# A change to a kernel

A Trainium2 kernel in raw Bass. Each change is traced through the code before it is run; then its result is given, and at the end why.

## The inputs

The reference program's inputs, by name, type and shape:

~~~text
x: float32 [3125, 256]
src: int32 [50000]
dst: int32 [50000]
edge_weight: float32 [50000]
L0_gnn_W_self: float32 [256, 256]
L0_gnn_W_neigh: float32 [256, 256]
L0_gnn_bias: float32 [256]
L0_ffn_ln_w: float32 [256]
L0_ffn_ln_b: float32 [256]
L0_ffn_W: float32 [256, 256]
L0_ffn_b: float32 [256]
~~~

## The kernel

This version passes the check below. Parts that the changes do not touch are left out, as marked.

~~~python
from contextlib import ExitStack
import concourse.bass as bass
from concourse import mybir
F32 = mybir.dt.float32
F16 = mybir.dt.float16
I32 = mybir.dt.int32
ALU = mybir.AluOpType
ACT = mybir.ActivationFunctionType
AX_X = mybir.AxisListType.X
def gnn_ffn_kernel(nc, x, src, dst, edge_weight, w_self, w_neigh, gnn_bias, ln_w, ln_b, w_ffn, b_ffn, out):
    N, C = x.shape
    E = src.shape[0]
    STEPS = 30
    LN_EPS = 1e-5
    EPS_WSUM = 1e-8
    EPS_NORM = 1e-12
    Y_SCALE = 100.0
    P = 112
    PJ = P // 4
    NT = -(-N // P)
    KC = C // 128
    GT = 4
    NG = NT // GT
    B = GT * P
    PA = 96
    PB = N // NT
    REST = N - PB * NT
    W = 64
    W_SHIFT = 6
    EG = 256
    RQ = 98
    GROUPS = 2 * RQ
    LAST = E - (GROUPS - 1) * EG
    SPAN = 3200
    SHIFT = 0.25
    RING = 28
    RG = RING // 2
    SEG = 4
    SEGS = RING // SEG
    BODIES = GROUPS // RG
    assert GT == 4 and NG == 7 and SPAN >= N + W and SPAN >= NT * P and NT == NG * GT and C == 256 and 0 < LAST <= EG
    assert GROUPS % RG == 0 and RING % SEG == 0 and 1 << W_SHIFT == W and PA < PB == P - 1 and NT == 2 * BODIES
    ln1_dram = nc.dram_tensor("ln1_scratch", [NT * P, C], F32, kind="Internal").ap()
    with ExitStack() as ctx:
        def sb(name, shape, dt=F32):
            return ctx.enter_context(nc.sbuf_tensor(name, shape, dt))
        def sem(name):
            return ctx.enter_context(nc.semaphore(name))
        x_sb = sb("x_sb", [P, NT, C])
        y_sb = sb("y_sb", [P, NT, C])
        work_all = sb("work", [128, NT, C])
        work = work_all[0:P, :, :]
        gath = sb("gath", [128, RING, C])
        row_slot = sb("row_slot", [P, 2, C])
        lnT = sb("lnT", [128, 2, KC, P])
        numT = sb("numT", [128, KC, SPAN])
        iota_f = sb("iota_f", [128, SPAN])
        parts = work_all[:, :, :].rearrange("p t c -> p (t c)").bitcast(F16).rearrange("p (m t c) -> p m t c", m=2, t=NT)
        hot = sb("hot", [P, 2, 2, 128], F16)
        node_id = sb("node_id", [P, NT])
        srcF = sb("srcF", [128, BODIES + 1])
        src_col = sb("src_col", [128, 1])
        gath_flat = gath[:, :, :].rearrange("p r c -> p (r c)")
        uT = gath_flat[:, 0:2 * KC * B].rearrange("p (r k n) -> p r k n", r=2, k=KC)
        sqT = gath_flat[:, 2 * KC * B:4 * KC * B].rearrange("p (r k n) -> p r k n", r=2, k=KC)
# ... lines 66 to 121 left out
        ps = ctx.enter_context(nc.psum_tensor("ps", [128, 8, 512], F32))
        psA = ps[:, 0:3, :]
        psB = ps[:, 3:8, :]
        psZ = ps[:, 0:4, :]
        ps_src = ps[0:P, 2, 0:128]
        psD = ps[:, 7, 0:C]
        psF = ps[:, 4:6, :]
        psS = ps[:, 6, 0:128]
# ... lines 130 to 146 left out
        s_ln1v = sem("ln1_last_group_made")
        s_ln1w = sem("ln1_in_dram")
        s_wTt = sem("weights_transposed")
        s_wTe = sem("weights_evicted")
        s_fold = sem("weights_folded")
        s_bff = sem("ffn_bias_product")
        s_row = sem("row_slot_filled")
        s_xT = sem("ln1_transposed")
        s_xTe = sem("ln1T_evicted")
        s_self = sem("self_product")
        s_selfe = sem("self_summed")
        s_idx = sem("indices_ready")
# ... lines 159 to 163 left out
        s_high1 = sem("ln1_high_parts")
        s_low1 = sem("ln1_low_parts")
        s_col = sem("dense_source_column_ready")
        s_sbc = sem("dense_sources_spread")
        s_hot = sem("dense_onehot_ready")
        s_dense = sem("dense_chunk_product")
        s_filled = sem("dense_slot_filled")
        s_win = sem("window_product")
        s_num = sem("window_added")
# ... lines 173 to 210 left out
        s_zr = sem("last_product_rows")
        s_res = sem("result_ready")
        s_out = sem("out_written")
        block = ctx.enter_context(nc.Block())
        K_LAST = STEPS * NG
        K_END = K_LAST + NG
        UNROLL = 2 * NG
        FOLDED = KC + 3 + 4 * KC
        LEAD = 2
        FIRST_STEPS = 5
        HALF = (0, 1)
        BANK = (0, 4, 0, 4, 0, 4, 4)
        NA = 5
        BIAS_AT = (3, 4, 5, 6, K_LAST - 5, K_LAST - 3, K_LAST - 1)
        LASTG = (REST - 1) // GT
        def rows_of(g):
            return slice(g * GT, (g + 1) * GT)
        def row_blocks(dram):
            return dram[0:PB * NT, :].rearrange("(p t) c -> p t c", t=NT)
        def last_partition(dram):
            return dram[PB * NT:N, :].rearrange("(a t) c -> a t c", a=1)
        def ffn_slots(slot, eng, layer_step=None):
            if layer_step:
                for g in range(FIRST_STEPS):
                    layer_step(g)
            for q in range(NG + 1):
                slot(q, q)
                if layer_step and FIRST_STEPS + q < NG + LEAD:
                    layer_step(FIRST_STEPS + q)
            with eng.Fori(0, (STEPS - 2) // 2) as it:
                for i in range(NG + 1, NG + 1 + UNROLL):
                    slot(it * UNROLL + i, i)
            for q in range(K_LAST - NG + 1, K_END):
                slot(q, q)
        def lagged(q, d):
            return not isinstance(q, int) or 0 <= q - d < K_LAST
        def wait_block(eng, s, q, d):
            if not isinstance(q, int) or q - d >= 0:
                eng.wait_ge(s, q - d + 1 if isinstance(q, int) else q + (1 - d))
        def adds_squares(i):
            return i % UNROLL in (1, 3, 5, 7, 9, 11, 13)
        def adds_silu(i):
            return i % UNROLL in (2, 6, 10)
        def halves(g):
            return [(0, 2), (2, GT)] if g in HALF else [(0, GT)]
        def neigh_bank(t):
            return BANK[t // GT] + t % GT
        def stats_of(r, row):
            return stats[:, r, :].rearrange("p (b y) -> p b y", y=32)[:, :, row]
        RUNS = [(0, BODIES - 1, 2), (BODIES - 1, BODIES, 2)]
        DENSE = 4
        TRANSPOSE_AT, PRODUCT_AT, SUM_AT = (2, 9), (4, 11), (5, 12)
        def load_edges(eng, table, tile, s):
            full = table[0:RQ * EG].rearrange("(r k) -> r k", k=EG)
            eng.dma_start(tile[0:RQ, 0, :], full).then_inc(s, 16)
            rest = table[RQ * EG:(GROUPS - 1) * EG].rearrange("(r k) -> r k", k=EG)
            eng.dma_start(tile[0:PA, 1, :], rest[0:PA, :]).then_inc(s, 16)
            eng.dma_start(tile[PA:RQ - 1, 1, :], rest[PA:RQ - 1, :]).then_inc(s, 16)
            tail = table[(GROUPS - 1) * EG:E].rearrange("(a k) -> a k", a=1)
            eng.dma_start(tile[RQ - 1:RQ, 1, 0:LAST], tail).then_inc(s, 16)
        def fill_edges(eng, table, tile, s):
            fill = table[E - (EG - LAST):E].rearrange("(a k) -> a k", a=1)
            eng.dma_start(tile[RQ - 1:RQ, 1, LAST:EG], fill).then_inc(s, 16)
        @block.sync
        def _(sp):
            for g in range(NG):
                sp.dma_start(x_sb[0:PA, rows_of(g), :], row_blocks(x)[0:PA, rows_of(g), :]).then_inc(s_x[g], 16)
            load_edges(sp, dst, small_i, s_dst)
            fill_edges(sp, dst, small_i, s_dst)
            sp.wait_ge(s_dve, 1)
            load_edges(sp, edge_weight, rows_w, s_wts)
            for m, w in enumerate((w_self, w_neigh, w_ffn)):
                sp.dma_start(w_raw[:, m, :, :], w.rearrange("(k p) c -> p k c", p=128)).then_inc(s_par, 16)
            sp.dma_start(lnw_bc[:], ln_w.rearrange("(a c) -> a c", a=1).broadcast_to([128, C])).then_inc(s_par, 16)
            sp.dma_start(bias_bc[:], gnn_bias.rearrange("(a c) -> a c", a=1).broadcast_to([P, C])).then_inc(s_par, 16)
            sp.dma_start(bff_bc[:], b_ffn.rearrange("(a c) -> a c", a=1).broadcast_to([P, C])).then_inc(s_par, 16)
            sp.dma_start(lnb_col[:], ln_b.rearrange("(k p) -> p k", p=128), allow_slow_non_contiguous=True).then_inc(s_par, 16)
            sp.dma_start(bff_col[:], b_ffn.rearrange("(k p) -> p k", p=128), allow_slow_non_contiguous=True).then_inc(s_par, 16)
            ln1_out = ln1_dram.rearrange("(p t) c -> p t c", t=NT)
            for g in range(NG):
                if g < NA:
                    sp.wait_ge(s_ln1, (g + 1) * GT)
                else:
                    sp.wait_ge(s_ln1v, (g - NA + 1) * GT)
                sp.dma_start(ln1_out[:, rows_of(g), :], y_sb[:, rows_of(g), :]).then_inc(s_ln1w, 16)
            for g in range(NG):
                sp.wait_ge(s_res, 2 * g + 2)
                sp.dma_start(row_blocks(out)[0:PA, rows_of(g), :], x_sb[0:PA, rows_of(g), :]).then_inc(s_out, 16)
                sp.dma_start(row_blocks(out)[PA:PB, rows_of(g), :], x_sb[PA:PB, rows_of(g), :]).then_inc(s_out, 16)
                if g == LASTG:
                    sp.dma_start(last_partition(out), x_sb[PB:P, 0:REST, :]).then_inc(s_out, 16)
            sp.wait_ge(s_out, 16 * (2 * NG + 1))
            sp.wait_ge(s_ln1w, 16 * NG)
        @block.gpsimd
        def _(pool):
            nc.gpsimd.memset(ident[:], 0.0).then_inc(s_pool, 1)
            pool.wait_ge(s_pool, 1)
            nc.gpsimd.affine_select(out=ident[:], in_=ident[:], compare_op=ALU.not_equal, fill=1.0, base=0,
                                    pattern=[[-1, 128]], channel_multiplier=1).then_inc(s_ident, 1)
# ... lines 310 to 317 left out
            for g in range(NG):
# ... lines 319 to 324 left out
                nc.gpsimd.tensor_scalar(shift[:, rows], sd[:, rows], -1.0, SHIFT, ALU.mult, ALU.add).then_inc(s_rec, 1)
            pool.wait_ge(s_ln1w, 16 * NG)
            def gather(r, signal):
                nc.gpsimd.indirect_dma_start(
                    out=gath[:, r, :], out_offset=None, in_=ln1_dram[:, :],
                    in_offset=bass.IndirectOffsetOnAxis(ap=idx[:, r:r + 1], axis=0)).then_inc(signal, 16)
            pool.wait_ge(s_idx, DENSE // SEG + 1)
            gather(DENSE, s_g[DENSE])
            with pool.Fori(0, BODIES) as i:
                for seg in range(SEGS):
                    pool.wait_ge(s_idx, i * SEGS + (seg + 1))
                    pool.sem_inc(s_go, 1)
                    for r in range(seg * SEG, (seg + 1) * SEG):
                        if r != DENSE:
                            gather(r, s_g[r])
            def layer_step(g):
# ... lines 341 to 353 left out
            def bias_residual(g):
                pool.wait_ge(s_first, g + 1)
                nc.gpsimd.tensor_tensor(x_sb[:, rows_of(g), :], x_sb[:, rows_of(g), :],
                                        bff_bc[:, :].unsqueeze(1).broadcast_to([P, GT, C]), ALU.add).then_inc(s_xb, 1)
            def add_silu(q, i):
                if adds_silu(i - 1):
                    for c in range(KC):
                        wait_block(pool, s_silu[c], q, 1)
                    wait_block(pool, s_sum2, q, 4)
                    nc.gpsimd.tensor_tensor(pair[:, :], sT[:, (i - 1) % NG, 0, :], sT[:, (i - 1) % NG, 1, :], ALU.add).then_inc(s_sp, 1)
                else:
                    pool.sem_inc(s_sp, 1)
            def rstd_of(q, i, b, r):
                wait_block(pool, s_sumT, q, b)
                wait_block(pool, s_m2, q, b)
                nc.gpsimd.tensor_tensor(vstep[:, r, :], stats_of(r, 16), mean2[:, r, :], ALU.subtract).then_inc(s_v, 1)
                wait_block(pool, s_v, q, b)
                wait_block(pool, s_fac, q, b + 2)
                nc.gpsimd.tensor_tensor(rstep[:, r, :], vstep[:, r, :], mhalf[:, :], ALU.pow).then_inc(s_rs, 1)
            def low_part(q, b, g):
                wait_block(pool, s_hn, q, b)
                wait_block(pool, s_hi, q, b)
                nc.gpsimd.tensor_tensor(loT[:, g, :, :], hnT[:, g, :, :], hiT[:, g, :, :], ALU.subtract).then_inc(s_lo, 1)
            def slot(q, i):
                if isinstance(q, int) and q in BIAS_AT:
                    bias_residual(BIAS_AT.index(q))
                if lagged(q, 1):
                    add_silu(q, i)
                if lagged(q, 2):
                    rstd_of(q, i, 2, (i - 2) % 2)
                if lagged(q, 4):
                    low_part(q, 4, (i - 4) % NG)
            pool.wait_ge(s_cst, 3)
            ffn_slots(slot, pool, layer_step)
        @block.scalar
        def _(act):
            act.dma_start(x_sb[PB:P, 0:REST, :], last_partition(x)).then_inc(s_xe, 16)
            for g in range(NG):
                if g == LASTG:
                    load_edges(act, src, src_i, s_src)
                    fill_edges(act, src, src_i, s_src)
                    act.wait_ge(s_touch, 2)
                act.dma_start(x_sb[PA:PB, rows_of(g), :], row_blocks(x)[PA:PB, rows_of(g), :]).then_inc(s_x[g], 16)
            for g in range(NA):
                act.wait_ge(s_rec, g + 1)
                for t in range(g * GT, (g + 1) * GT):
                    nc.scalar.activation(y_sb[:, t, :], x_sb[:, t, :], ACT.Identity, bias=shift[:, t:t + 1],
                                         scale=rstd[:, t:t + 1]).then_inc(s_ln1, 1)
            act.wait_ge(s_pad, 1)
            nc.scalar.copy(numT[:, :, :].rearrange("p k n -> p (k n)"),
                           zero_col[:, 0:1].broadcast_to([128, KC * SPAN])).then_inc(s_num, 1)
            for g in range(NG):
                if g >= NA:
                    act.wait_ge(s_ln1v, (g - NA + 1) * GT)
                else:
                    act.wait_ge(s_ln1, (g + 1) * GT)
                nc.scalar.copy(parts[0:P, 0, rows_of(g), :], y_sb[:, rows_of(g), :]).then_inc(s_high1, 1)
            for m in range(4):
                act.wait_ge(s_wTt, m + 1)
                nc.scalar.copy(neighT[:, :, 0:C] if m == 1 else wT_all[:, m, :, :], psB[:, m % 2, 0:KC * C].rearrange("p (k c) -> p k c", k=KC)).then_inc(s_wTe, 1)
            act.wait_ge(s_touch, 1)
            nc.scalar.activation(touched[:], touch[:], ACT.Silu)
            act.wait_ge(s_ln1v, (NG - NA) * GT)
            act.wait_ge(s_srcF, 2)
            act.wait_ge(s_g[DENSE], 16)
            act.sem_inc(s_filled, 1)
            for first, end, tiles in RUNS:
                with act.Fori(first, end) as i:
                    if end < BODIES:
                        nc.scalar.copy(src_col[:, :], srcF[:, bass.ds(i + 2, 1)]).then_inc(s_col, 1)
                    for u in range(tiles):
                        nc.scalar.copy(row_slot[:, u, :], y_sb[:, bass.ds(i * 2 + u, 1), :].rearrange("p a c -> p (a c)")).then_inc(s_row, 1)
                        act.wait_ge(s_xT, i * 2 + (u + 1))
                        nc.scalar.copy(lnT[:, u, :, :], psA[:, u, 0:KC * P].rearrange("p (k n) -> p k n", k=KC)).then_inc(s_xTe, 1)
                    if end < BODIES:
                        act.wait_ge(s_dense, i * RG + (RG + 1))
                        nc.scalar.copy(gath[:, DENSE, :], psD).then_inc(s_filled, 1)
            def squares(g):
                for t in range(g * GT, (g + 1) * GT):
                    act.wait_ge(s_gsum, t + 1)
                    nc.scalar.activation(work[:, t, :], y_sb[:, t, :], ACT.Square, accum_out=ssq[:, t:t + 1]).then_inc(s_ss, 1)
            def first_rows(g):
                act.wait_ge(s_shift, g + 1)
                for t in range(g * GT, (g + 1) * GT):
                    ins = nc.scalar.activation(y_sb[:, t, :], x_sb[:, t, :], ACT.Identity, bias=shift[:, t:t + 1],
                                               scale=rstd[:, t:t + 1])
                ins.then_inc(s_first, 1)
            def layer_step(g):
                if g < NG:
                    squares(g)
                if g >= LEAD:
                    first_rows(g - LEAD)
            def tanh_chunk(q, i, c):
                wait_block(act, s_z[c], q, 0)
                first = isinstance(q, int) and q < NG
                nc.scalar.activation(uT[:, i % 2, c, :], psZ[:, (i % 2) * KC + c, 0:B], ACT.Tanh,
                                     bias=zero_col[:, 0:1] if first else bcol[:, c:c + 1],
                                     scale=1.0 / Y_SCALE).then_inc(s_tanh[c], 1)
            def silu_chunk(q, i, c):
                wait_block(act, s_u, q, 1)
                if c == 0:
                    wait_block(act, s_hi, q, NG + 1)
                    if isinstance(q, int) and q == 1:
                        act.wait_ge(s_np, NT)
                first = isinstance(q, int) and q - 1 < NG
                nc.scalar.activation(sT[:, (i - 1) % NG, c, :], uT[:, (i - 1) % 2, c, :], ACT.Silu,
                                     bias=zero_col[:, 0:1] if first else bcol[:, c:c + 1],
                                     scale=1.0 / Y_SCALE).then_inc(s_silu[c], 1)
            def square_rows(q, i):
                for c in range(KC):
                    wait_block(act, s_silu[c], q, 1)
                wait_block(act, s_sum2, q, 3)
                if adds_squares(i - 1):
                    wait_block(act, s_sqp, q, 3)
                    if isinstance(q, int) and q == 2:
                        act.wait_ge(s_gsum, NT)
                    nc.scalar.activation(psQ, sT[:, (i - 1) % NG, 1, :], ACT.Square)
                    nc.scalar.activation(sqT[:, (i - 1) % 2, 0, :], sT[:, (i - 1) % NG, 0, :], ACT.Square).then_inc(s_sq, 1)
                else:
                    nc.scalar.activation(sqT[:, (i - 1) % 2, :, :], sT[:, (i - 1) % NG, :, :], ACT.Square).then_inc(s_sq, 1)
            def square_means(q, i, b, r):
                wait_block(act, s_sumT, q, b)
                wait_block(act, s_v, q, b + 2)
                if adds_squares(i - b):
                    nc.scalar.activation(mean2[:, r, :], stats_of(r, 0), ACT.Square).then_inc(s_m2, 1)
                else:
                    nc.scalar.activation(mean2[:, r, :], stats_of(r, 0), ACT.Square).then_inc(s_m0, 1)
                    if isinstance(q, int):
                        act.wait_ge(s_m0, (q - b) // 2 + 1)
                    else:
                        act.wait_ge(s_m0, q // 2 + (1 - b // 2))
                    nc.scalar.activation(mean2[:, r, :], mean2[:, r, :], ACT.Identity, bias=neg_eps[:, 0:1]).then_inc(s_m2, 1)
            def slot(q, i):
                if lagged(q, 0):
                    tanh_chunk(q, i, 0)
                    tanh_chunk(q, i, 1)
                if lagged(q, 1):
                    silu_chunk(q, i, 0)
                    silu_chunk(q, i, 1)
                if lagged(q, 2):
                    square_means(q, i, 2, (i - 2) % 2)
                if lagged(q, 1):
                    square_rows(q, i)
            ffn_slots(slot, act, layer_step)
        @block.vector
        def _(dve):
# ... lines 500 to 527 left out
            def x_stats(g):
                tiles = range(g * GT, (g + 1) * GT)
                dve.wait_ge(s_x[g], 32)
                if g == 0:
                    dve.wait_ge(s_xe, 16)
                for t in tiles:
                    nc.vector.bn_stats(st[:, t, :], x_sb[:, t, :]).then_inc(s_stat0, 1)
                dve.wait_ge(s_stat0, g * 2 * GT + GT)
                for t in tiles:
                    nc.vector.bn_aggr(mv[:, t, :], st[:, t, :]).then_inc(s_stat0, 1)
                dve.wait_ge(s_stat0, (g + 1) * 2 * GT)
                nc.vector.tensor_scalar(var[:, rows_of(g)], mv[:, rows_of(g), 1], LN_EPS, None, ALU.add).then_inc(s_var, 1)
            per = GROUPS * 2
            x_stats(0)
            for g in range(NG):
                if g + 1 < NG:
                    x_stats(g + 1)
                if g >= NA:
                    dve.wait_ge(s_rec, g + 1)
                    for t in range(g * GT, (g + 1) * GT):
                        nc.vector.tensor_scalar(y_sb[:, t, :], x_sb[:, t, :], rstd[:, t:t + 1], shift[:, t:t + 1],
                                                ALU.mult, ALU.add).then_inc(s_ln1v, 1)
                if g == 3:
                    dve.wait_ge(s_src, 80)
                    nc.vector.tensor_copy(rows_s[0:RQ, :, :], src_i[0:RQ, :, :]).then_inc(s_idxE, 1)
                if g == 4:
                    dve.wait_ge(s_idxT, 1)
                    nc.vector.tensor_copy(srcT[:, 0:per].rearrange("p (g h) -> p h g", h=2),
                                          psA[:, 0, 0:per].rearrange("p (h g) -> p h g", h=2)).then_inc(s_idxE, 1)
                    nc.vector.memset(srcF[:, BODIES:BODIES + 1], 0.0).then_inc(s_srcF, 1)
                    nc.vector.tensor_copy(srcF[:, 0:BODIES], psA[:, 0, 0:GROUPS].rearrange("p (i j) -> p j i", j=RG)[:, DENSE // 2, :]).then_inc(s_srcF, 1)
                if g == 5:
                    dve.wait_ge(s_idxE, 3)
# ... lines 561 to 564 left out
            nc.vector.tensor_copy(dstT[:, 0:GROUPS, :].rearrange("p g h -> p h g"),
                                  psA[:, 1, 0:per].rearrange("p (h g) -> p h g", h=2)).then_inc(s_tabE, 1)
            dve.wait_ge(s_tabT, 2)
            nc.vector.tensor_copy(tab[:, :, :].rearrange("p g a -> p a g"), psB[0:1, 0, 0:2 * GROUPS].rearrange("p (a g) -> p a g", a=2)).then_inc(s_tabE, 1)
            dve.wait_ge(s_tabT, 3)
            nc.vector.tensor_copy(wT[:, 0:GROUPS, :].rearrange("p g h -> p h g"),
                                  psB[:, 1, 0:per].rearrange("p (h g) -> p h g", h=2)).then_inc(s_tabE, 1)
            dve.wait_ge(s_tabE, 11)
            dve.wait_ge(s_par, 8 * 16)
            for k in range(KC):
                nc.vector.tensor_tensor(w_fold[:, k, :], w_raw[:, 2, k, :], lnw_bc[:, :], ALU.mult).then_inc(s_fold, 1)
            nc.vector.tensor_reduce(rowsum[:, 0:2, :], w_raw[:, 0:2, :, :], AX_X, ALU.add).then_inc(s_fold, 1)
            dve.wait_ge(s_fold, KC + 1)
            nc.vector.tensor_reduce(rowsum[:, 2, :], w_fold[:, :, :], AX_X, ALU.add).then_inc(s_fold, 1)
            dve.wait_ge(s_fold, KC + 2)
            nc.vector.tensor_scalar(rowmean[:, :, :], rowsum[:, :, :], 1.0 / C, None, ALU.mult).then_inc(s_fold, 1)
            dve.wait_ge(s_fold, KC + 3)
            for m in range(2):
                for k in range(KC):
                    nc.vector.tensor_scalar(w_raw[:, m, k, :], w_raw[:, m, k, :], rowmean[:, m, k:k + 1], None,
                                            ALU.subtract).then_inc(s_fold, 1)
            for k in range(KC):
                nc.vector.tensor_scalar(w_fold[:, k, :], w_fold[:, k, :], rowmean[:, 2, k:k + 1], Y_SCALE,
                                        ALU.subtract, ALU.mult).then_inc(s_fold, 1)
            for k in range(KC):
                nc.vector.tensor_copy(lnb_mat[:, k, :], lnb_col[:, k:k + 1].broadcast_to([128, P])).then_inc(s_fold, 1)
            dve.wait_ge(s_wTe, 4)
            nc.vector.tensor_copy(w16[:, 0, :, :], wT_all[:, 3, :, :]).then_inc(s_w16, 1)
            dve.wait_ge(s_w16, 1)
            nc.vector.tensor_tensor(w16[:, 1, :, :], wT_all[:, 3, :, :], w16[:, 0, :, :], ALU.subtract).then_inc(s_w16, 1)
            dve.wait_ge(s_bff, 1)
            nc.vector.tensor_tensor(bff_bc[:, :], bff_bc[:, :], psB[0:P, 0, 0:C], ALU.add).then_inc(s_fold, 1)
            dve.wait_ge(s_bff, 2)
            nc.vector.tensor_tensor(bcol[:, :], bff_col[:, :], psB[:, 1, 0:KC], ALU.add).then_inc(s_fold, 1)
            dve.wait_ge(s_fold, FOLDED + 2)
            nc.vector.tensor_scalar(b100[:, :], bcol[:, :], Y_SCALE, None, ALU.mult).then_inc(s_fold, 1)
            dve.sem_inc(s_selfe, 2)
            extra = dve.alloc_register("vector_extra_windows")
            column = dve.alloc_register("window_column")
            entry = [dve.alloc_register(f"vector_entry_{n}") for n in range(2 * RG)]
            dve.reg_mov(extra, 0)
            def make_onehot(o, g, k, s):
                for h in range(2):
                    nc.vector.tensor_scalar(o[:, h, :], iota_f[:, 0:W] if k is None else iota_f[:, bass.ds(k * W, W)],
                                            dstT[:, bass.ds(g, 1), h], wT[:, bass.ds(g, 1), h],
                                            ALU.is_equal, ALU.mult).then_inc(s, 1)
            def add_window(at, slot, s):
                cols = numT[:, :, bass.ds(at, W)]
                nc.vector.tensor_tensor(cols, cols, psB[:, slot, 0:KC * W].rearrange("p (c w) -> p c w", w=W),
                                        ALU.add).then_inc(s, 1)
            def self_sum(t, u):
                dve.wait_ge(s_self, t + 1)
                nc.vector.tensor_tensor(y_sb[:, bass.ds(t, 1), :].rearrange("p a c -> p (a c)"), psB[0:P, 2 + u, 0:C],
                                        bias_bc[:, :], ALU.add).then_inc(s_selfe, 1)
            def dense_onehot(n, c):
                nc.vector.tensor_tensor(hot[:, c, :, :], ps_src.unsqueeze(1).broadcast_to([P, 2, 128]),
                                        node_id[:, 2 * n:2 * n + 2].unsqueeze(2).broadcast_to([P, 2, 128]),
                                        ALU.is_equal).then_inc(s_hot, 1)
            for g in range(NG):
                dve.wait_ge(s_high1, g + 1)
                nc.vector.tensor_tensor(parts[0:P, 1, rows_of(g), :], y_sb[:, rows_of(g), :], parts[0:P, 0, rows_of(g), :],
                                        ALU.subtract).then_inc(s_low1, 1)
            dve.wait_ge(s_pad, 6)
            dve.wait_ge(s_cst, 3)
            make_onehot(onehot[:, 0, :, :], 0, None, s_oh)
            dve.wait_ge(s_node, 1)
            dve.wait_ge(s_sbc, 1)
            dense_onehot(0, 0)
            for first, end, tiles in RUNS:
                with dve.Fori(first, end) as i:
                    dve.load(entry, tab[0:1, bass.ds(i * RG, RG), :].rearrange("a g b -> a (g b)"))
                    for j in range(RG):
                        g = i * RG + j
                        make_onehot(onehot[:, (j + 1) % 2, :, :], g + 1, None, s_oh)
                        dve.wait_ge(s_win, g + 1)
                        dve.wait_ge(s_num, g + 1)
                        dve.wait_ge(s_xnum, dve.snap(extra, min_val=0, max_val=GROUPS * SPAN // W) + 1)
                        add_window(dve.snap(entry[2 * j], min_val=0, max_val=N - 1), j % 2, s_num)
                        count = dve.snap(entry[2 * j + 1], min_val=1, max_val=SPAN // W)
                        with dve.If(count > 1):
                            dve.reg_add(column, entry[2 * j], W)
                            with dve.Fori(1, count) as k:
                                done = dve.snap(extra, min_val=0, max_val=GROUPS * SPAN // W)
                                make_onehot(onehot[:, j % 2, :, :], g, k, s_xoh)
                                dve.wait_ge(s_num, g + 2)
                                dve.wait_ge(s_xnum, done + 1)
                                dve.wait_ge(s_xwin, done + 1)
                                add_window(dve.snap(column, min_val=0, max_val=N - 1), j % 2, s_xnum)
                                dve.reg_add(column, column, W)
                                dve.reg_add(extra, extra, 1)
                        if end < BODIES:
                            if j + 1 == RG:
                                dve.wait_ge(s_sbc, i + 2)
                            dve.wait_ge(s_dense, g + 1)
                            dense_onehot((j + 1) % RG, (j + 1) % 2)
                        if j % 2:
                            a = (j // 2) * SEG
                            nc.vector.tensor_copy(idx[:, a:a + SEG],
                                                  srcT[:, bass.ds((i + 1) * RING + a, SEG)]).then_inc(s_idx, 1)
                        if j in SUM_AT[0:tiles]:
                            self_sum(i * 2 + SUM_AT.index(j), SUM_AT.index(j))
            def layer_sum(g):
                for a, b in halves(g):
                    n = 2 * (g + sum(1 for other in HALF if other < g) + (a > 0))
                    rows = slice(g * GT + a, g * GT + b)
                    dve.wait_ge(s_np, g * GT + b)
                    nc.vector.tensor_scalar(wsum[:, rows], ps[0:P, BANK[g] + a:BANK[g] + b, C], EPS_WSUM, None, ALU.max).then_inc(s_rw, 1)
                    dve.wait_ge(s_rw, n + 1)
                    nc.vector.reciprocal(wsum[:, rows], wsum[:, rows]).then_inc(s_rw, 1)
                    dve.wait_ge(s_rw, n + 2)
                    for t in range(g * GT + a, g * GT + b):
                        nc.vector.scalar_tensor_tensor(out=y_sb[:, t, :], in0=ps[0:P, neigh_bank(t), 0:C], scalar=wsum[:, t:t + 1],
                                                       in1=y_sb[:, t, :], op0=ALU.mult, op1=ALU.add).then_inc(s_gsum, 1)
            def residual(g):
                dve.wait_ge(s_norm, g + 1)
                for t in range(g * GT, (g + 1) * GT):
                    nc.vector.scalar_tensor_tensor(out=x_sb[:, t, :], in0=y_sb[:, t, :], scalar=norm[:, t:t + 1],
                                                   in1=x_sb[:, t, :], op0=ALU.mult, op1=ALU.add).then_inc(s_sum, 1)
                for t in range(g * GT, (g + 1) * GT):
                    dve.wait_ge(s_sum, 3 * g * GT + t % GT + 1)
                    nc.vector.bn_stats(st[:, t, :], x_sb[:, t, :]).then_inc(s_sum, 1)
                for t in range(g * GT, (g + 1) * GT):
                    dve.wait_ge(s_sum, (3 * g + 1) * GT + t % GT + 1)
                    nc.vector.bn_aggr(mv[:, t, :], st[:, t, :]).then_inc(s_sum, 1)
                dve.wait_ge(s_sum, 3 * (g + 1) * GT)
                nc.vector.tensor_scalar(var[:, rows_of(g)], mv[:, rows_of(g), 1], LN_EPS, 1.0 / Y_SCALE ** 2,
                                        ALU.add, ALU.mult).then_inc(s_var, 1)
            dve.wait_ge(s_selfe, NT + 2)
            def layer_step(g):
                if g < NG:
                    layer_sum(g)
                if 1 <= g <= NG:
                    residual(g - 1)
            def sum_u(q, i):
                for c in range(KC):
                    wait_block(dve, s_tanh[c], q, 0)
                nc.vector.tensor_tensor(uT[:, i % 2, :, :], psZ[:, (i % 2) * KC:(i % 2 + 1) * KC, 0:B], uT[:, i % 2, :, :],
                                        ALU.add).then_inc(s_u, 1)
            def strips(rows):
                return rows.rearrange("p k (x y) -> p k x y", y=PJ)
            def factors(r):
                return psF[:, r, :].rearrange("p (x y) -> p x y", y=32)[:, :, 0:PJ].unsqueeze(1).broadcast_to(
                    [128, KC, 4 * GT, PJ])
            def sums_to_columns(q, b, r):
                wait_block(dve, s_sum2, q, b)
                wait_block(dve, s_m2, q, b + 2)
                wait_block(dve, s_v, q, b + 2)
                nc.vector.transpose(stats[:, r, :], psS).then_inc(s_sumT, 1)
            def normalize(q, b, r, g):
                wait_block(dve, s_fac, q, b)
                nc.vector.tensor_tensor(strips(hnT[:, g, :, :]), strips(sT[:, g, :, :]), factors(r), ALU.mult).then_inc(s_hn, 1)
            def add_squares(q, i):
                if adds_squares(i - 1):
                    wait_block(dve, s_sq, q, 1)
                    nc.vector.scalar_tensor_tensor(out=sqT[:, (i - 1) % 2, 0, :], in0=psQ, scalar=LN_EPS * C / 128,
                                                   in1=sqT[:, (i - 1) % 2, 0, :], op0=ALU.add, op1=ALU.add).then_inc(s_sqp, 1)
                else:
                    dve.sem_inc(s_sqp, 1)
            def high_part(q, b, r, g):
                nc.vector.tensor_tensor(strips(hiT[:, g, :, :]), strips(sT[:, g, :, :]), factors(r), ALU.mult).then_inc(s_hi, 1)
            def result(g, n):
                dve.wait_ge(s_zr, g * 2 + n + 1)
                dve.wait_ge(s_xb, g + 1)
                rows = x_sb[:, g * GT + 2 * n:g * GT + 2 * n + 2, :].rearrange("p t c -> p (t c)")
                nc.vector.scalar_tensor_tensor(out=rows, in0=psZ[0:P, ((g + K_LAST) % 2) * 2 + n, :], scalar=1.0 / Y_SCALE,
                                               in1=rows, op0=ALU.mult, op1=ALU.add).then_inc(s_res, 1)
# ... lines 731 to 748 left out
        def _(pe):
            def transpose(o, i, n):
                return nc.tensor.transpose(o, i, ident[0:n, 0:n])
            pe.wait_ge(s_ident, 1)
            def transpose_table(o, table):
                for h in range(2):
                    for q in range(2):
                        at = h * GROUPS + q * RQ
                        mm = transpose(o[:, at:at + RQ], table[0:RQ, q, h * 128:(h + 1) * 128], RQ)
                return mm
            pe.wait_ge(s_idxE, 2)
            transpose_table(psA[:, 0, :], rows_s).then_inc(s_idxT, 1)
            pe.wait_ge(s_tabE, 8)
            transpose_table(psA[:, 1, :], rows_d).then_inc(s_tabT, 1)
            for c in range(4):
                mm = transpose(psB[0:1, 0, c * RQ:(c + 1) * RQ], tab_cols[0:RQ, c:c + 1], RQ)
# ... lines 765 to 773 left out
                for ki in range(KC):
                    for ko in range(KC):
                        w = w_raw[:, m, ko, ki * 128:(ki + 1) * 128] if m < 3 else w_fold[:, ko, ki * 128:(ki + 1) * 128]
                        mm = transpose(psB[:, m % 2, ki * C + ko * 128:ki * C + (ko + 1) * 128], w, 128)
                mm.then_inc(s_wTt, 1)
            pe.wait_ge(s_wTe, 4)
            for k in range(KC):
                mm = nc.tensor.matmul(psB[0:P, 0, 0:C], lnb_mat[:, k, :], wT_all[:, 2, k, :], start=(k == 0), stop=(k == KC - 1))
            mm.then_inc(s_bff, 1)
            for d in range(KC):
                for k in range(KC):
                    mm = nc.tensor.matmul(psB[:, 1, d:d + 1], wT_all[:, 2, k, d * 128:(d + 1) * 128], lnb_col[:, k:k + 1],
                                          start=(k == 0), stop=(k == KC - 1))
            mm.then_inc(s_bff, 1)
            pe.wait_ge(s_fold, FOLDED + 2)
            pe.wait_ge(s_cst, 3)
            extra = pe.alloc_register("tensor_extra_windows")
            entry = [pe.alloc_register(f"tensor_entry_{n}") for n in range(2 * RG)]
            pe.reg_mov(extra, 0)
            def window(j, s):
                for c in range(KC):
                    for h in range(2):
                        rows = gath[:, 2 * j + h, c * 128:(c + 1) * 128]
                        mm = nc.tensor.matmul(psB[:, j % 2, c * W:(c + 1) * W], rows, onehot[:, j % 2, h, :],
                                              start=(h == 0), stop=(h == 1))
                mm.then_inc(s, 1)
            def self_transposes(t, u):
                pe.wait_ge(s_row, t + 1)
                for k in range(KC):
                    mm = transpose(psA[:, u, k * P:(k + 1) * P], row_slot[:, u, k * 128:(k + 1) * 128], P)
                mm.then_inc(s_xT, 1)
            def self_product(t, u):
                pe.wait_ge(s_xTe, t + 1)
                pe.wait_ge(s_selfe, t + 1)
                for k in range(KC):
                    mm = nc.tensor.matmul(psB[0:P, 2 + u, 0:C], lnT[:, u, k, :], wT_all[:, 0, k, :],
                                          start=(k == 0), stop=(k == KC - 1))
                mm.then_inc(s_self, 1)
            def spread_sources(column):
                transpose(ps_src, column.broadcast_to([128, P]), 128).then_inc(s_sbc, 1)
            def dense_chunk(n):
                for t in range(2):
                    for m in range(2):
                        mm = nc.tensor.matmul(psD, hot[:, n % 2, t, :], parts[0:P, m, 2 * n + t, :],
                                              start=(n == 0 and t == 0 and m == 0), stop=(n == RG - 1 and t == 1 and m == 1))
                mm.then_inc(s_dense, 1)
            pe.wait_ge(s_srcF, 2)
            spread_sources(srcF[:, 1:2])
            pe.sem_inc(s_dense, 1)
            pe.wait_ge(s_num, 1)
            for first, end, tiles in RUNS:
                with pe.Fori(first, end) as i:
                    pe.load(entry, tab[0:1, bass.ds(i * RG, RG), :].rearrange("a g b -> a (g b)"))
                    for j in range(RG):
                        g = i * RG + j
                        for h in range(2):
                            if 2 * j + h == DENSE:
                                pe.wait_ge(s_filled, i + 1)
                            else:
                                pe.wait_ge(s_g[2 * j + h], i * 16 + 16)
                        pe.wait_ge(s_oh, g * 2 + 2)
                        window(j, s_win)
                        count = pe.snap(entry[2 * j + 1], min_val=1, max_val=SPAN // W)
                        with pe.If(count > 1):
                            with pe.Fori(1, count) as k:
                                pe.wait_ge(s_xoh, pe.snap(extra, min_val=0, max_val=GROUPS * SPAN // W) * 2 + 2)
                                window(j, s_xwin)
                                pe.reg_add(extra, extra, 1)
                        if end < BODIES:
                            pe.wait_ge(s_hot, g + 1)
                            if j == RG - 1:
                                pe.wait_ge(s_col, i + 1)
                                spread_sources(src_col[:, 0:1])
                            pe.wait_ge(s_low1, j // 2 + 1)
                            if j == 0:
                                pe.wait_ge(s_filled, i + 1)
                            dense_chunk(j)
                        if j in TRANSPOSE_AT[0:tiles]:
                            self_transposes(i * 2 + TRANSPOSE_AT.index(j), TRANSPOSE_AT.index(j))
                        if j in PRODUCT_AT[0:tiles]:
                            self_product(i * 2 + PRODUCT_AT.index(j), PRODUCT_AT.index(j))
            pe.wait_ge(s_num, GROUPS + 1)
            pe.wait_ge(s_xnum, pe.snap(extra, min_val=0, max_val=GROUPS * SPAN // W) + 1)
            pe.wait_ge(s_selfe, NT + 2)
            num_tile = numT[:, :, 0:NT * P].rearrange("p k (n t) -> p k t n", t=NT)
            def neigh_products(g):
                for t in range(g * GT, (g + 1) * GT):
                    if g >= 2:
                        pe.wait_ge(s_gsum, t - (GT if g == NG - 1 else 2 * GT) + 1)
                    for k in range(KC):
                        mm = nc.tensor.matmul(ps[0:P, neigh_bank(t), 0:C + 1], num_tile[:, k, t, :], neighT[:, k, :],
                                              start=(k == 0), stop=(k == KC - 1))
                    mm.then_inc(s_np, 1)
            def layer_step(g):
                if g < FIRST_STEPS:
                    neigh_products(g)
                if g == FIRST_STEPS - 1:
                    neigh_products(NG - 2)
                if g == NG - 1:
                    neigh_products(NG - 1)
            TERMS = [(c, wp, part) for part, wp in ((0, 0), (0, 1), (1, 0)) for c in range(KC)]
            def first_chunk(q, i, d):
                if q >= 2:
                    pe.wait_ge(s_u, q - 1)
                if d == 0:
                    pe.wait_ge(s_first, q + 1)
                    if q < 2:
                        pe.wait_ge(s_gsum, FIRST_STEPS * GT)
                for j in range(GT):
                    mm = transpose(psZ[:, (i % 2) * KC + d, j * P:(j + 1) * P], y_sb[:, q * GT + j, d * 128:(d + 1) * 128], P)
                mm.then_inc(s_z[d], 1)
            def chunk(q, i, d):
                wait_block(pe, s_u, q, 2)
                g = i % NG
                if d == 0:
                    wait_block(pe, s_hi, q, NG)
                    wait_block(pe, s_lo, q, NG)
                for n, (c, wp, part) in enumerate(TERMS):
                    mm = nc.tensor.matmul(psZ[:, (i % 2) * KC + d, 0:B], w16[:, wp, c, d * 128:(d + 1) * 128],
                                          (loT if part else hiT)[:, g, c, :], start=(n == 0), stop=(n == len(TERMS) - 1))
                mm.then_inc(s_z[d], 1)
            def last_rows(q, n):
                g = q - K_LAST
                if q - 2 < K_LAST:
                    pe.wait_ge(s_u, q - 1)
                else:
                    pe.wait_ge(s_res, (g - 2) * 2 + n + 1)
                if n == 0:
                    pe.wait_ge(s_hi, q - NG + 1)
                    pe.wait_ge(s_lo, q - NG + 1)
# ... lines 904 to 931 left out
            def spread_factors(q, b, r):
                wait_block(pe, s_rs, q, b)
                wait_block(pe, s_hi, q, b + 2)
                for n in range(GT):
                    mm = transpose(psF[:, r, n * 128:(n + 1) * 128], rstep[:, r, n:n + 1].broadcast_to([128, 128]), 128)
                mm.then_inc(s_fac, 1)
            def main(q, i, d):
                if isinstance(q, int) and q < NG:
                    first_chunk(q, i, d)
                elif isinstance(q, int) and q >= K_LAST:
                    last_rows(q, d)
                else:
                    chunk(q, i, d)
            def slot(q, i):
                main(q, i, 0)
                main(q, i, 1)
                if lagged(q, 2):
                    column_sums(q, i, 2, (i - 2) % 2, (i - 2) % NG)
                if lagged(q, 3):
                    spread_factors(q, 3, (i - 3) % 2)
            pe.wait_ge(s_w16, 2)
            ffn_slots(slot, pe, layer_step)
_INS = ['x', 'src', 'dst', 'edge_weight', 'L0_gnn_W_self', 'L0_gnn_W_neigh', 'L0_gnn_bias', 'L0_ffn_ln_w',
        'L0_ffn_ln_b', 'L0_ffn_W', 'L0_ffn_b']
def kernel(**inputs):
    import numpy as _np
    import concourse.bacc as _bacc
    from concourse import mybir as _mybir
    from concourse.bass_utils import run_bass_kernel_spmd as _run
    nc = _bacc.Bacc("TRN2", target_bir_lowering=False, num_devices=1)
    arrays, args = {}, []
    for name in _INS:
        a = _np.ascontiguousarray(inputs[name])
        arrays[f"in_{name}_dram"] = a
        args.append(nc.dram_tensor(f"in_{name}_dram", a.shape, _mybir.dt.from_np(a.dtype), kind="ExternalInput").ap())
    out = nc.dram_tensor("out_0_dram", inputs['x'].shape, _mybir.dt.float32, kind="ExternalOutput").ap()
# ... lines 968 to 971 left out
~~~

## The check

Each version is built for the chip and then run in the instruction-level simulator with its race detector on. The run must end, and the outputs must be finite and agree with the reference within bounds. A version can fail by a data race, a semaphore race, a deadlock, NaN or inf, wrong values, a read of memory that it has not written, or a refusal by the build. The simulator fills memory that was never written with NaN and refuses most reads of bytes that still belong to an earlier tile.

## Change 1, to the kernel above

~~~diff
--- before.py
+++ after.py
@@ -257,7 +257,8 @@
             return BANK[t // GT] + t % GT
         def stats_of(r, row):
             return stats[:, r, :].rearrange("p (b y) -> p b y", y=32)[:, :, row]
-        RUNS = [(0, BODIES - 1, 2), (BODIES - 1, BODIES, 2)]
+        RUNS = [(0, BODIES - 1, 2), (BODIES - 1, BODIES, 0)]
+        AHEAD = 2
         DENSE = 4
         TRANSPOSE_AT, PRODUCT_AT, SUM_AT = (2, 9), (4, 11), (5, 12)
         def load_edges(eng, table, tile, s):
@@ -417,17 +418,21 @@
             act.wait_ge(s_srcF, 2)
             act.wait_ge(s_g[DENSE], 16)
             act.sem_inc(s_filled, 1)
-            for first, end, tiles in RUNS:
-                with act.Fori(first, end) as i:
-                    if end < BODIES:
-                        nc.scalar.copy(src_col[:, :], srcF[:, bass.ds(i + 2, 1)]).then_inc(s_col, 1)
-                    for u in range(tiles):
-                        nc.scalar.copy(row_slot[:, u, :], y_sb[:, bass.ds(i * 2 + u, 1), :].rearrange("p a c -> p (a c)")).then_inc(s_row, 1)
-                        act.wait_ge(s_xT, i * 2 + (u + 1))
-                        nc.scalar.copy(lnT[:, u, :, :], psA[:, u, 0:KC * P].rearrange("p (k n) -> p k n", k=KC)).then_inc(s_xTe, 1)
-                    if end < BODIES:
-                        act.wait_ge(s_dense, i * RG + (RG + 1))
-                        nc.scalar.copy(gath[:, DENSE, :], psD).then_inc(s_filled, 1)
+            def self_columns(q, u):
+                act.wait_ge(s_xT, q + 1)
+                nc.scalar.copy(lnT[:, u, :, :], psA[:, u, 0:KC * P].rearrange("p (k n) -> p k n", k=KC)).then_inc(s_xTe, 1)
+            for u in range(AHEAD):
+                nc.scalar.copy(row_slot[:, u, :], y_sb[:, NT - AHEAD + u, :]).then_inc(s_row, 1)
+            for u in range(AHEAD):
+                self_columns(u, u)
+            first, end, tiles = RUNS[0]
+            with act.Fori(first, end) as i:
+                nc.scalar.copy(src_col[:, :], srcF[:, bass.ds(i + 2, 1)]).then_inc(s_col, 1)
+                for u in range(tiles):
+                    nc.scalar.copy(row_slot[:, u, :], y_sb[:, bass.ds(i * 2 + u, 1), :].rearrange("p a c -> p (a c)")).then_inc(s_row, 1)
+                    self_columns(i * 2 + (u + AHEAD), u)
+                act.wait_ge(s_dense, i * RG + (RG + 1))
+                nc.scalar.copy(gath[:, DENSE, :], psD).then_inc(s_filled, 1)
             def squares(g):
                 for t in range(g * GT, (g + 1) * GT):
                     act.wait_ge(s_gsum, t + 1)
@@ -612,8 +617,8 @@
                 cols = numT[:, :, bass.ds(at, W)]
                 nc.vector.tensor_tensor(cols, cols, psB[:, slot, 0:KC * W].rearrange("p (c w) -> p c w", w=W),
                                         ALU.add).then_inc(s, 1)
-            def self_sum(t, u):
-                dve.wait_ge(s_self, t + 1)
+            def self_sum(t, q, u):
+                dve.wait_ge(s_self, q + 1)
                 nc.vector.tensor_tensor(y_sb[:, bass.ds(t, 1), :].rearrange("p a c -> p (a c)"), psB[0:P, 2 + u, 0:C],
                                         bias_bc[:, :], ALU.add).then_inc(s_selfe, 1)
             def dense_onehot(n, c):
@@ -630,6 +635,10 @@
             dve.wait_ge(s_node, 1)
             dve.wait_ge(s_sbc, 1)
             dense_onehot(0, 0)
+            dve.wait_ge(s_ln1w, 16 * NG)
+            dve.wait_ge(s_low1, NG)
+            for u in range(AHEAD):
+                self_sum(NT - AHEAD + u, u, u)
             for first, end, tiles in RUNS:
                 with dve.Fori(first, end) as i:
                     dve.load(entry, tab[0:1, bass.ds(i * RG, RG), :].rearrange("a g b -> a (g b)"))
@@ -662,7 +671,7 @@
                             nc.vector.tensor_copy(idx[:, a:a + SEG],
                                                   srcT[:, bass.ds((i + 1) * RING + a, SEG)]).then_inc(s_idx, 1)
                         if j in SUM_AT[0:tiles]:
-                            self_sum(i * 2 + SUM_AT.index(j), SUM_AT.index(j))
+                            self_sum(i * 2 + SUM_AT.index(j), i * 2 + (SUM_AT.index(j) + AHEAD), SUM_AT.index(j))
             def layer_sum(g):
                 for a, b in halves(g):
                     n = 2 * (g + sum(1 for other in HALF if other < g) + (a > 0))
@@ -820,6 +829,10 @@
             pe.wait_ge(s_srcF, 2)
             spread_sources(srcF[:, 1:2])
             pe.sem_inc(s_dense, 1)
+            for u in range(AHEAD):
+                self_transposes(u, u)
+            for u in range(AHEAD):
+                self_product(u, u)
             pe.wait_ge(s_num, 1)
             for first, end, tiles in RUNS:
                 with pe.Fori(first, end) as i:
@@ -849,9 +862,9 @@
                                 pe.wait_ge(s_filled, i + 1)
                             dense_chunk(j)
                         if j in TRANSPOSE_AT[0:tiles]:
-                            self_transposes(i * 2 + TRANSPOSE_AT.index(j), TRANSPOSE_AT.index(j))
+                            self_transposes(i * 2 + (TRANSPOSE_AT.index(j) + AHEAD), TRANSPOSE_AT.index(j))
                         if j in PRODUCT_AT[0:tiles]:
-                            self_product(i * 2 + PRODUCT_AT.index(j), PRODUCT_AT.index(j))
+                            self_product(i * 2 + (PRODUCT_AT.index(j) + AHEAD), PRODUCT_AT.index(j))
             pe.wait_ge(s_num, GROUPS + 1)
             pe.wait_ge(s_xnum, pe.snap(extra, min_val=0, max_val=GROUPS * SPAN // W) + 1)
             pe.wait_ge(s_selfe, NT + 2)
~~~

### Trace

1. The diff, hunk by hunk.
 - RUNS: the last run goes from 2 tiles to 0; `AHEAD = 2` is new.
 - ACT: new `self_columns`; a prologue copies y_sb tiles 26 and 27 to row_slot (s_row) and fills lnT from psA (s_xT, s_xTe). Only RUNS[0] is looped, with tile indices in the waits shifted by 2.
 - DVE `self_sum(t, q, u)`: the wait uses q, the y_sb index uses t.
 - DVE prologue: waits on s_ln1w and s_low1, then two sums into y_sb tiles 26 and 27 from PSUM banks 5 and 6.
 - DVE loop: q = i*2 + idx + 2.
 - PE prologue: two transposes (banks 0, 1) and two products (banks 5, 6) before `pe.wait_ge(s_num, 1)`.
 - PE loop: sequence numbers shifted by 2.

2. Constants. GROUPS = 196 and RG = 14 give BODIES = 14; NT = 28. The main run is i = 0..12 with two tiles each, so t = 0..25; the prologue takes t = 26, 27. All 28 are covered once. Sequence number q: prologue 0, 1; i = 0 gives 2, 3; i = 6 gives 14, 15; i = 12 gives 26, 27. The tile in row_slot for q is t = q-2 in the loop (`y_sb[:, bass.ds(i * 2 + u, 1), :]`), and DVE writes `self_sum(i * 2 + idx, i * 2 + (idx + AHEAD), idx)`, so the same t pairs with the same q. In the prologue `NT - AHEAD + u` appears on both ACT and DVE. The products land in the right tiles.

3. s_row, s_xT and s_xTe counts. ACT's s_row after the prologue is 2; at i = 0 the two copies make 3 and 4. PE at i = 0, j = 2 waits s_row >= 3 and at j = 9 waits >= 4. At i = 12 the waits are 27 and 28, and ACT ends at 2 + 26 = 28. ACT waits s_xT >= q+1 and PE waits s_xTe >= q+1, each with a single producer engine. Every count is reached exactly.

4. s_selfe. `dve.sem_inc(s_selfe, 2)` starts it at 2. PE prologue products wait for 1 and 2, which are met. q = 2 waits for 3, which is the prologue sum q = 0, the last reader of bank 5; q = 3 waits for 4, the last reader of bank 6. The final value is 2 + 2 + 26 = 30, and `pe.wait_ge(s_selfe, NT + 2)` and the DVE wait both ask for 30.

5. Is row_slot overwritten too early? ACT's loop copy at i = 0, u = 0 follows `self_columns(0, 0)` and `self_columns(1, 1)`, which waited s_xT >= 1 and 2. PE has finished reading both slots. Later writes of slot u come after the wait on the previous q of that slot.

6. Is lnT[u] overwritten while a product reads it? ACT writes lnT[:, 0] for q = 2 after s_xT >= 3. PE issues transposes 2 after products 0 and 1, and the Trainium skill's TensorE page states that matmuls start and complete in program order. So s_xT = 3 implies product 0 is done. Within the loop the order transposes u0, product u0, transposes u1, product u1 keeps this.

7. Is PSUM bank 0 or 1 overwritten while ACT reads it? Transposes 2 are issued after `self_product(0, 0)` and `(1, 1)`, which waited s_xTe 1 and 2. In the prologue transposes 1 go to bank 1 while ACT may read bank 0: different banks, which the Trainium skill's PSUM page allows at once. Older DVE readers of banks 0 and 1 (srcT, srcF, dstT) ended before `pe.wait_ge(s_fold, FOLDED + 2)`: DVE waited `s_tabE, 11` and `s_idxE, 3` before the folds, and PE waits `s_srcF, 2`. Lines 561-564 are left out, but printed readers are all covered.

8. Banks 5 and 6 in the prologue. Printed earlier uses of psB are slots 0 and 1 (banks 3 and 4). ps_src is bank 2, psD bank 7. While DVE reads ps_src in `dense_onehot(0, 0)`, PE writes banks 0, 1, 5, 6. No shared bank. While DVE sums from bank 5, PE may write bank 6, window bank 3 or psD's bank 7. This closes.

9. Who still reads y_sb tiles 26 and 27 when DVE overwrites them? Four readers exist.
 - The DMA of group 6 to ln1_dram: DVE waits `s_ln1w, 16 * NG` = 112, the full total of seven DMAs, so no partial count can satisfy it.
 - ACT's high-part copy: DVE waited s_high1 up to 7 in the low-part loop.
 - DVE's own low-part read: `dve.wait_ge(s_low1, NG)`.
 - ACT's row_slot copy: s_row to transposes to s_xT to s_xTe to product to s_self, on which `self_sum` waits.
 The gather reads ln1_dram, not y_sb. Loop copies on ACT read only tiles 0..25, so no later ACT row copy sees a summed tile.

10. Is the ACT prologue's source written? Tiles 26 and 27 belong to group 6 >= NA, made by DVE under s_ln1v; ACT waits `s_ln1v, (NG - NA) * GT` = 8 just before. `wT_all[:, 0]` is covered by `pe.wait_ge(s_wTe, 4)`; bias_bc by DVE's s_par wait of 128.

11. Does the prologue close a wait cycle? PE waits for s_row from ACT. ACT first waits s_g[DENSE] (Pool: s_ln1w and s_idx >= 2), s_srcF and s_ln1v. The gather needs the ln1 stores and index copies, and the body-0 indices must be made by DVE before its loop; their lines seem to be among those left out. The loop only writes body i+1's columns, so nothing printed makes them depend on the new DVE waits. DVE waits s_sbc, which PE raises in `spread_sources` before the new transposes. ACT needs nothing from PE between there and s_xT. The chain is ACT copies, PE transposes, ACT lnT, PE products, DVE sums; it runs one way. `pe.wait_ge(s_num, 1)` is met by ACT's numT fill, which is earlier on ACT.

12. The removed last ACT body. In it `end < BODIES` was false, so only tile work is lost. PE and DVE still run i = 13 with slices `[0:0]`, so neither waits for it. s_filled reaches 1 + 13 = 14, and PE at i = 13 waits i + 1 = 14. ACT's last s_dense wait is 12*14 + 15 = 183, and PE gives 1 + 13*14 = 183.

13. ACT now reaches `squares(0)` during body 13. It writes work, which aliases parts. `act.wait_ge(s_gsum, t + 1)` needs layer_sum, which needs s_np, which PE raises after all dense chunks and `s_num, GROUPS + 1`. The early arrival is held.

14. Legality of new forms. `bass.ds(26, 1)` with an int matches `make_onehot(..., 0, None, ...)`, which already puts an int in `bass.ds(g, 1)`. `y_sb[:, 26, :]` is [112, 256], as is the row_slot slice. `q + 1` on a loop expression has the form PE already builds with `t + 1`. No SBUF growth.

15. Weighing. No count, bank or buffer reuse failed. The riskiest new access is DVE's early write of y_sb tiles 26 and 27, which the loop previously ordered only through windows; `dve.wait_ge(s_ln1w, 16 * NG)` with the s_high1 and s_self waits closes it. The forecast is a pass; the remaining doubt is the left-out lines.

Verdict before the run: it passes the check (chance of passing: 92 in 100).

### Result

The version passed the check.

## Why change 1 passed

A near version failed with a data race:

~~~text
RaceCondition: Single-core race (core 0)
WRITE(y_sb) without proper synchronization with prior op READ(y_sb) which is DVE instruction #129, but this WRITE is only synchronized with DVE instructions through #121.
Prior Instruction I-1676 : DVE TensorTensor wait:S[ln1_high_parts]>=7 out=[dt.float16@work_set+13312:[[14336, 112], [1, 1024]]] in=[dt.float32@y_sb_set+6144:[[7168, 112], [1, 1024]], dt.float16@work_set+6144:[[14336, 112], [1, 1024]]] op=AluOpType.subtract  update:S[ln1_low_parts]++1
[cut]
~~~

From that version to this one:

~~~diff
--- before.py
+++ after.py
@@ -637,4 +637,5 @@
             dense_onehot(0, 0)
             dve.wait_ge(s_ln1w, 16 * NG)
+            dve.wait_ge(s_low1, NG)
             for u in range(AHEAD):
                 self_sum(NT - AHEAD + u, u, u)
~~~

The easiest place to break is the DVE's early overwrite of y_sb tiles 26 and 27. The low-part loop still reads `y_sb[:, rows_of(g), :]` just before it, on the same engine.

`dve.wait_ge(s_low1, NG)` keeps it right: s_low1 reaches 7 only when all seven subtractions have completed. The near version lacked just that line. Its message names a DVE subtract that waits `ln1_high_parts` >= 7, so g = 6. It reads y_sb from offset 6144 = 24*256 for 1024 elements, tiles 24 to 27. The writing instruction is not printed; it is likely the prologue `self_sum`. The message says that the write is synchronized with DVE instructions only through #121, while the read is #129.

The deciding rule comes from the message: the checker does not take DVE program order as ordering a write after an earlier read. The Trainium skill's VectorE page measures stale read-after-write without a semaphore; on this write-after-read it does not say, and no chip was run.

Before the change, these tiles were summed in body 13. PE's dense chunks had waited `s_low1, j // 2 + 1`, up to 7, and DVE had waited on s_dense, so the order came through PE. The other readers are closed by s_ln1w at 112, by s_high1, and by s_self.

The trace in hindsight. The forecast was right. Step 9 decided it, by listing DVE's own low-part read and closing it with `dve.wait_ge(s_low1, NG)`.

Step 15 is false in "`dve.wait_ge(s_ln1w, 16 * NG)` with the s_high1 and s_self waits closes it": the near version had those three and raced; s_low1 at 7 is also needed. Its "previously ordered only through windows" is false too: `dve.wait_ge(s_dense, g + 1)` also ordered it, behind PE's s_low1 waits.

Recounted and sound: s_row 28, s_selfe 30, s_filled 14, s_dense 183, s_ln1w 112.

Step 11 rested on left-out lines for the body-0 indices; the pass settles that no deadlock occurs in the simulator.

To carry over. When work that overwrites a buffer is hoisted ahead of a loop, list every earlier reader, those on the same DVE queue included, and check that a completion wait covers each one once the loop's indirect waits no longer do.
